# A change to a kernel

A Trainium2 kernel in Tile for eight cores. Each change is traced through the code before it is run; then its result is given, and at the end why.

## The inputs

From the reference program:

~~~python
kernel_name = 'mk_recurrent_d2_jaxref_r8_7eacc9'
~~~

The reference program's inputs, by name, type and shape, before any split over the cores:

~~~text
L0_attn_x: bfloat16 [4, 512, 128]
L0_attn_Wq: bfloat16 [128, 128]
L0_attn_Wk: bfloat16 [128, 128]
L0_attn_Wv: bfloat16 [128, 128]
L0_attn_Wo: bfloat16 [128, 128]
L0_attn_bo: bfloat16 [128]
L0_attn_wk_comp: bfloat16 [16]
L0_attn_wv_comp: bfloat16 [16]
L0_attn_pe: bfloat16 [16, 128]
L0_attn_Wg: bfloat16 [128, 3]
L0_attn_bg: bfloat16 [3]
L0_ffn_W1: bfloat16 [8, 128, 512]
L0_ffn_b1: bfloat16 [8, 512]
L0_ffn_W2: bfloat16 [8, 512, 128]
L0_ffn_b2: bfloat16 [8, 128]
L0_ffn_Wr: bfloat16 [128, 8]
L0_ffn_br: bfloat16 [8]
L1_attn_ln_w: bfloat16 [128]
L1_attn_ln_b: bfloat16 [128]
L1_attn_W_qkv: bfloat16 [128, 384]
L1_attn_b_qkv: bfloat16 [384]
L1_attn_W_proj: bfloat16 [128, 128]
L1_attn_b_proj: bfloat16 [128]
L1_ffn_gate_w: bfloat16 [128, 8]
L1_ffn_gate_b: bfloat16 [8]
L1_ffn_w1: bfloat16 [8, 128, 512]
L1_ffn_b1: bfloat16 [8, 512]
L1_ffn_w2: bfloat16 [8, 512, 128]
L1_ffn_b2: bfloat16 [8, 128]
~~~

## The kernel

This version passes the check below. Parts that the changes do not touch are left out, as marked.

~~~python
import functools
import ml_dtypes
import numpy as np
import concourse.bass as bass
import concourse.tile as tile
from concourse import mybir
from concourse.libnrt import (
    PhysicalAddress,
    get_dma_mask_from_physical,
    logical_to_physical_core_id,
)
F32 = mybir.dt.float32
BF = mybir.dt.bfloat16
U32 = mybir.dt.uint32
AF = mybir.ActivationFunctionType
ALU = mybir.AluOpType
AX = mybir.AxisListType
BIG = 1.0e30
SCALE = float(1.0 / np.sqrt(8.0))
EPS = 1e-5
# ... lines 21 to 27 left out
def _tables():
# ... lines 29 to 52 left out
    ident = np.eye(128, dtype=np.float32)
# ... lines 54 to 71 left out
    cneg = np.tile((-1e-30 * (np.arange(8) + 1))[None, :], (128, 1))
    iota8 = np.tile(np.arange(8)[None, :], (128, 1))
# ... lines 74 to 77 left out
def _ranks(arm):
    base = arm.logical - arm.logical % 8
    phys = [logical_to_physical_core_id(base + q, arm.node_id_4, trn_type="TRN2") for q in range(8)]
    return arm.logical % 8, phys
def _target(arm, rank):
    me, phys = _ranks(arm)
    pa = PhysicalAddress.from_phys(phys[rank], node_id=arm.node_id_4)
    return dict(
        pid=pa.pnc,
        routing_id=pa.rid,
        dma_engine_mask=get_dma_mask_from_physical(int(arm) % 128, phys[rank]),
    )
def kernel(tc, ins, outs):
    nc = tc.nc
    out = outs[0]
    v, sc, g, te = nc.vector, nc.scalar, nc.gpsimd, nc.tensor
# ... lines 94 to 105 left out
    with sb_cm as sb, ps_cm as psp, f_cm as fp, acc_cm as accp:
        cnt = [0]
        def T(shape, dt=BF, name=None):
            cnt[0] += 1
            return sb.tile(list(shape), dt, name=f"{name or 't'}_{cnt[0]}")
        def PS(shape, dt=F32):
            cnt[0] += 1
            return psp.tile(list(shape), dt, name=f"ps_{cnt[0]}", tag="ps")
        def PF(shape, dt=F32):
            cnt[0] += 1
            return fp.tile(list(shape), dt, name=f"pf_{cnt[0]}", tag="pf")
        def ACC(shape, dt=F32):
            cnt[0] += 1
            return accp.tile(list(shape), dt, name=f"acc_{cnt[0]}", tag="acc")
        def mm(o, l, r, start, stop, chk=False):
            return te.matmul(o, l, r, start=start, stop=stop, skip_group_check=not chk)
# ... lines 122 to 125 left out
        sc.dma_start(out=com[:], in_=t_com_a[:, :])
# ... lines 127 to 131 left out
        ident = com[:, 0:128]
# ... lines 133 to 145 left out
        cneg, iota8, kk16 = hf[:, 0:8], hf[:, 8:16], hf[:, 16:32]
        hm32, em32, id8, spos = hf[:, 32:36], hf[:, 36:40], hf[:, 40:48], hf[:, 48:56]
        sc.dma_start(out=W3[:, 256:384], in_=ins["L0_attn_Wv"][:, :])
        W1s, W2s = [], []
# ... lines 150 to 152 left out
        def load_w(L, n1, n2):
# ... lines 154 to 156 left out
            for hh in range(2):
                es = slice(4 * hh, 4 * hh + 4)
                nc.sync.dma_start(
                    out=W2s[L][:, es, :, :], in_=ins[n2][es, :, :].rearrange("e (p c) d -> p e c d", c=4)
# ... lines 161 to 165 left out
        rowb = T([128, 400], BF, "rowb")
        v.memset(rowb[:], 0.0)
        b1t = T([128, 8, 4], BF, "b1t")
        g.dma_start(out=wkv[0:16, 0:1], in_=ins["L0_attn_wk_comp"][:].unsqueeze(1))
        g.dma_start(out=wkv[0:16, 1:2], in_=ins["L0_attn_wv_comp"][:].unsqueeze(1))
        Wgr = T([128, 11], BF, "Wgr")
        g.dma_start(out=Wgr[:, 0:3], in_=ins["L0_attn_Wg"][:, :])
        g.dma_start(out=Wgr[:, 3:11], in_=ins["L0_ffn_Wr"][:, :])
        g.dma_start(out=rowb[0:1, 0:3], in_=ins["L0_attn_bg"][:].unsqueeze(0))
        g.dma_start(out=rowb[0:1, 3:11], in_=ins["L0_ffn_br"][:].unsqueeze(0))
        g.dma_start(out=pe[0:16, :], in_=ins["L0_attn_pe"][:, :])
        g.dma_start(out=b1t[:], in_=ins["L0_ffn_b1"].rearrange("e (p c) -> p e c", c=4))
# ... lines 178 to 184 left out
            in_=t_mask[bass.ds(half, 1), :, :].squeeze(0).rearrange("p (j k) -> p j k", j=8),
        )
        load_w(0, "L0_ffn_W1", "L0_ffn_W2")
        b2pad = T([128, 128], BF, "b2pad")
        g.memset(b2pad[:], 0.0)
        g.dma_start(out=b2pad[0:8, :], in_=ins["L0_ffn_b2"][:, :])
        g.dma_start(out=rowb[0:1, 16:144], in_=ins["L0_attn_bo"][:].unsqueeze(0))
        Wo = T([128, 128], BF, "Wo")
        nc.sync.dma_start(out=Wo[:], in_=ins["L0_attn_Wo"][:, :])
        xo = T([128, 2, 128], BF, "xo")
        nc.sync.dma_start(
            out=xo[:],
# ... lines 197 to 203 stand in the diff
        Wp = T([128, 128], BF, "Wp")
        nc.sync.dma_start(out=Wp[:], in_=ins["L1_attn_W_proj"][:, :])
        lnwb = T([128, 2], BF, "lnwb")
        g.dma_start(out=lnwb[:, 0:1], in_=ins["L1_attn_ln_w"][:].unsqueeze(1))
        g.dma_start(out=lnwb[:, 1:2], in_=ins["L1_attn_ln_b"][:].unsqueeze(1))
        bqk = T([128, 2], BF, "bqk")
        g.dma_start(out=bqk[:], in_=ins["L1_attn_b_qkv"][0:256].rearrange("(k p) -> p k", p=128))
        bv = T([1, 128], BF, "bv")
        g.dma_start(out=bv[:], in_=ins["L1_attn_b_qkv"][256:384].unsqueeze(0))
        gw = T([128, 8], BF, "gw")
        g.dma_start(out=gw[:], in_=ins["L1_ffn_gate_w"][:, :])
        gb = T([128, 8], BF, "gb")
        g.dma_start(out=gb[:], in_=ins["L1_ffn_gate_b"][:].partition_broadcast(128))
        b1o = T([128, 512], BF, "b1o")
        g.memset(b1o[:], 0.0)
        b2o = T([128, 128], BF, "b2o")
        g.memset(b2o[:], 0.0)
        g.dma_start(out=b1o[32:40, :], in_=ins["L1_ffn_b1"][:, :])
        g.dma_start(out=b2o[32:40, :], in_=ins["L1_ffn_b2"][:, :])
        g.dma_start(out=rowb[0:1, 144:272], in_=ins["L1_attn_b_proj"][:].unsqueeze(0))
        onerow = ident[:, 0:1].to_broadcast([128, 128])
        rwp = T([128, 2, 128], BF, "rwp")
        v.memset(rwp[:], 0.0)
# ... lines 227 to 236 left out
        negm0 = [T([128, 4, 32], BF, "negm0") for _ in range(2)]
        for t in range(2):
            v.memset(negm0[t][:], 0.0)
        V1 = T([128, 4, 16, 9], BF, "V1")
        g.memset(V1[:], 1.0)
        negm1 = T([128, 2, 4, 4, 32], BF, "negm1")
        g.memset(negm1[:], 0.0)
        wpad = T([128, 2, 128], BF, "wpad")
        g.memset(wpad[:], 0.0)
        every = [T([128, 7, 128], BF, "every") for _ in range(2)]
        for t in range(2):
            g.memset(every[t][:], 0.0)
        zoth = T([128, 256], BF, "zoth")
        cc_cm = tc.collective(
            replica_groups=GROUPS, shared_outs=[zoth[:], every[0][:], every[1][:]], sems=3
        )
        cc = cc_cm.__enter__()
        def rsqrt(var, rows, scale=1.0, bias=EPS, sgn=-0.5, name="rs"):
            l = T([128, rows], F32, name + "l")
            bt = T([128, 1], F32, name + "b")
            v.memset(bt[:], bias)
            sc.activation(l[:], var, AF.Ln, scale=scale, bias=bt[:])
            r = T([128, rows], F32, name)
            sc.activation(r[:], l[:], AF.Exp, scale=sgn)
            return r, l
# ... lines 262 to 290 left out
        for t in range(4):
            st6 = T([128, 6], F32, "st6")
            v.bn_stats(st6[:], xr[:, t, :])
            v.bn_aggr(mv[:, t, :], st6[:])
        rstd, _ = rsqrt(mv[:, :, 1], 4, name="rstd0")
        for t in range(4):
            v.tensor_scalar(xn[:, t, :], xr[:, t, :], mv[:, t, 0:1], rstd[:, t : t + 1], ALU.subtract, ALU.mult)
        xTp = PS([128, 512], BF)
        for t in range(4):
            te.transpose(xTp[:, 128 * t : 128 * t + 128], xn[:, t, :], ident)
        xnT = T([128, 512], BF, "xnT")
        v.tensor_copy(xnT[:, 256:512], xTp[:, bass.ds(half * 256, 256)])
        v.tensor_copy(xnT[:, 0:256], xTp[:, bass.ds((1 - half) * 256, 256)])
        Gp = PS([128, 4, 80])
        for t in range(4):
            mm(Gp[:, t, 0:72], xn[:, t, :], RT[:, t, :], True, True)
        Gq = PS([128, 8])
        for n_, t in enumerate(range(4)):
            mm(Gq[:], xn[:, t, :], trig[:, t, :], n_ == 0, n_ == 3)
        G = T([128, 8, 4, 8], BF, "G")
        sc.activation(
            G[:],
            Gp[:, :, 0:64].rearrange("p t (f b) -> p f t b", f=8),
            AF.Copy,
        )
        sc.activation(xcs[:, 64:96].rearrange("p (t b) -> p t b", t=4), Gp[:, :, 64:72], AF.Copy)
        Gqs = T([128, 8], BF, "Gqs")
        sc.activation(Gqs[:], Gq[:], AF.Copy)
        Up = PS([128, 4, 32])
        mm(Up[:], W3[:, 128:256], G[:, 0:4, :, :], True, False)
        mm(Up[:], W3s[:, 128:256], G[:, 4:8, :, :], False, True)
        Uq = PS([128, 4])
        mm(Uq[:], W3[:, 0:128], Gqs[:, 0:4], True, False)
        mm(Uq[:], W3s[:, 0:128], Gqs[:, 4:8], False, True)
        Um = T([128, 4, 32], F32, "Um")
        v.tensor_tensor(Um[:], Up[:], fm.unsqueeze(2).to_broadcast([128, 4, 32]), ALU.mult)
        Uqm = T([128, 4], F32, "Uqm")
        v.tensor_tensor(Uqm[:], Uq[:], fm, ALU.mult)
        ckf = T([128, 32], F32, "ckf")
        v.reduce_sum(ckf[:], Um[:].rearrange("p f n -> p n f"), axis=AX.X)
        qsum = T([128, 1], F32, "qsum")
        v.reduce_sum(qsum[:], Uqm[:], axis=AX.X)
        qsb = T([128, 1], BF, "qsb")
# ... lines 334 to 339 stand in the diff
        kp2 = PS([128, 512])
        mm(kp2[:], W3s[:, 128:256], xnT[:], True, True)
        kps = T([128, 2, 512], BF, "kps")
        sc.activation(kps[:, 0, :], kp[:], AF.Copy)
        sc.activation(kps[:, 1, :], kp2[:], AF.Copy)
        qp = PS([128, 2, 256])
        mm(qp[:, 0, :], W3[:, 0:128], xnT[:, 256:512], True, True)
        mm(qp[:, 1, :], W3s[:, 0:128], xnT[:, 256:512], True, True)
        q12 = T([128, 2, 256], BF, "q12")
        v.tensor_tensor(q12[:, 0, :], qp[:, 0, :], Ct[:, 256:512], ALU.mult)
        v.tensor_tensor(q12[:, 1, :], qp[:, 1, :], St[:, 256:512], ALU.mult)
        qT = T([128, 256], BF, "qT")
        v.tensor_tensor(qT[:], q12[:, 0, :], q12[:, 1, :], ALU.add)
        v.tensor_tensor(qk_s[:, 0, :], kps[:, 0, :], Ct, ALU.mult)
        v.tensor_tensor(qk_s[:, 1, :], kps[:, 1, :], St, ALU.mult)
        kT = T([128, 512], BF, "kT")
        v.tensor_tensor(kT[:], qk_s[:, 0, :], qk_s[:, 1, :], ALU.add)
# ... lines 357 to 360 left out
        for c in range(4):
            qv = qT[:].rearrange("p (j q) -> p j q", j=8)
            if c < 2:
                v.tensor_scalar(qbd[:, :, c, :], qv, hm32[:, c : c + 1], None, ALU.mult)
            else:
                sc.activation(qbd[:, :, c, :], qv, AF.Copy, scale=hm32[:, c : c + 1])
        sc.activation(kall[:, :, 64:96], kcs[:, 0:32].unsqueeze(1).to_broadcast([128, 8, 32]), AF.Copy)
        impp = PS([128, 32])
        mm(impp[:], qsb[:].to_broadcast([128, 128]), kcs[:, 0:32], True, True)
# ... lines 370 to 373 left out
        ix8 = T([128, 8], U32, "ix8")
        v.max_index(ix8[:], im8[:], imps[:])
        for i in range(2):
            idx = v.value_load(ix8[0:1, i : i + 1], min_val=0, max_val=31)
            col = (idx * 16 + (1 - half) * 256) % 512
            v.tensor_copy(
                kall[:, :, 96 + 8 * i : 104 + 8 * i],
                kT[:, bass.ds(col, 8)].unsqueeze(1).to_broadcast([128, 8, 8]),
            )
            v.tensor_copy(xcs[:, 96 + 8 * i : 104 + 8 * i], xnT[:, bass.ds(col, 8)])
# ... lines 384 to 386 left out
        v.scalar_tensor_tensor(
            pos[:],
            ixf[:].unsqueeze(2).to_broadcast([128, 2, 8]),
            16.0,
            kk16.rearrange("p (i k) -> p i k", i=2),
            ALU.mult,
            ALU.add,
        )
        v.tensor_tensor(
            msk2[:, :, 96:112],
            pos[:].rearrange("p i k -> p (i k)").unsqueeze(1).to_broadcast([128, 8, 16]),
            spos.unsqueeze(2).to_broadcast([128, 8, 16]),
            ALU.is_gt,
        )
        for hh in range(2):
            vp = PS([64, 4, 128])
            for k in range(4):
                j = 4 * hh + k
                mm(vp[:, k, :], xnT[:, 224 + 32 * j : 288 + 32 * j], W3[:, 256:384], True, True)
            sc.activation(
                Vw[:, 4 * hh : 4 * hh + 4, :, 0:8],
                vp[:].rearrange("p j (h d) -> p j h d", h=16),
                AF.Copy,
            )
        vcp = PS([128, 128])
        mm(vcp[:], xcs[:], W3[:, 256:384], True, False)
# ... lines 413 to 445 stand in the diff
        w1, w2 = W1s[0], W2s[0]
        w1v = w1[:].rearrange("p e (q c) -> p e q c", c=4)
        def ffn0_up(e):
            for c2 in range(2):
                hp = PF([128, 2, 256])
                for k in range(2):
                    c = 2 * c2 + k
                    mm(hp[:, k, :], w1v[:, e, :, c], xnT[:, 256:512], True, True)
                    sc.activation(hT[:, e, c, :], hp[:, k, :], AF.Relu, bias=b1f[:, e, c : c + 1])
        def ffn0_down(eh):
            for t in range(2):
                yp = PF([128, 4, 128])
                for k in range(4):
                    e = 4 * eh + k
                    for c in range(4):
                        mm(yp[:, k, :], hT[:, e, c, 128 * t : 128 * t + 128], w2[:, e, c, :], c == 0, c == 3)
                es = slice(4 * eh, 4 * eh + 4)
                v.tensor_tensor(
                    ys0[:, t, es, :],
                    yp[:],
                    rwp[:, t, es].unsqueeze(2).to_broadcast([128, 4, 128]),
                    ALU.mult,
                )
        def ffn0_sum():
            for t in range(2):
                mm(y0[:, t, :], rwT[:, 128 * t : 128 * t + 128], b2pad[:], t == 0, False)
            for t in range(2):
                for e in range(8):
                    mm(y0[:, t, :], ident, ys0[:, t, e, :], False, e == 7)
        gmx = T([128, 2], F32, "gmx")
        v.reduce_max(gmx[:], glg[:], axis=AX.X)
        v.tensor_tensor(glg[:], glg[:], gmx[:].unsqueeze(2).to_broadcast([128, 2, 3]), ALU.subtract)
        gex = T([128, 2, 3], F32, "gex")
        sc.activation(gex[:], glg[:], AF.Exp)
        gsm = T([128, 2], F32, "gsm")
        v.reduce_sum(gsm[:], gex[:], axis=AX.X)
        v.reciprocal(gsm[:], gsm[:])
        gat = T([128, 2, 3], F32, "gat")
        v.tensor_tensor(gat[:], gex[:], gsm[:].unsqueeze(2).to_broadcast([128, 2, 3]), ALU.mult)
        oT = T([128, 256], BF, "oT")
        PTs = []
        def l0_rows(t):
            R = T([128, 4, 4, 7], F32, "R")
            G4 = [slice(32 * i, 32 * i + 32) for i in range(4)]
            rps = [PS([128, 4, 112]) for _ in range(4)]
# ... lines 491 to 514 left out
            nTp = PS([128, 128], BF)
# ... lines 516 to 519 left out
        def l0_exp(t, nT):
            PT = T([112, 4, 4, 4, 32], BF, "PT")
            G4 = [slice(32 * i, 32 * i + 32) for i in range(4)]
            tps = [PS([112, 4, 128]) for _ in range(4)]
# ... lines 524 to 533 left out
            for i in range(4):
                sc.activation(
# ... lines 536 to 538 left out
                    scale=SCALE,
                )
            return PT
        def l0_pv(t, PT):
            ow = ACC([128, 16, 9])
            ocs = PS([128, 16, 18])
            for i in range(4):
                for c in range(4):
                    h = 4 * i + c
                    for k in range(4):
                        j = 4 * t + k
                        Q = slice(32 * k, 32 * k + 32)
                        te.matmul(
                            ow[Q, h, :], PT[0:64, i, k, c, :], Vw[:, j, h, :], start=True, stop=True,
                            skip_group_check=True, tile_position=(0, 32 * k),
                        )
                        te.matmul(
                            ocs[Q, h, :], PT[64:112, i, k, c, :], Vcs[64:112, h, :], start=True, stop=True,
                            skip_group_check=True, tile_position=(64, 32 * k),
                        )
            den = T([128, 3, 16], F32, "den")
            ocv = ocs[:].rearrange("p h (s k) -> p s h k", s=2)
            v.tensor_scalar(den[:, 0:2, :], ocv[:, :, :, 8], 1e-30, None, ALU.max)
            v.tensor_scalar(den[:, 2, :], ow[:, :, 8], 1e-30, None, ALU.max)
            v.reciprocal(den[:], den[:])
            v.tensor_tensor(
                den[:], den[:], gat[:, t, :].unsqueeze(2).to_broadcast([128, 3, 16]), ALU.mult
            )
            o3 = T([128, 3, 16, 8], BF, "o3")
            v.tensor_tensor(
                o3[:, 0:2], ocv[:, :, :, 0:8], den[:, 0:2].unsqueeze(3).to_broadcast([128, 2, 16, 8]), ALU.mult
            )
            v.tensor_tensor(
                o3[:, 2], ow[:, :, 0:8], den[:, 2].unsqueeze(2).to_broadcast([128, 16, 8]), ALU.mult
            )
            o01 = T([128, 128], BF, "o01")
            fl = o3[:].rearrange("p s h d -> p s (h d)")
            v.tensor_tensor(o01[:], fl[:, 0], fl[:, 1], ALU.add)
            v.tensor_tensor(o01[:], o01[:], fl[:, 2], ALU.add)
            oTp = PS([128, 128], BF)
            te.transpose(oTp[:], o01[:], ident)
            v.tensor_copy(oT[:, 128 * t : 128 * t + 128], oTp[:])
            s0 = PS([128, 128])
            mm(s0[:], oT[:, 128 * t : 128 * t + 128], Wo[:], True, False)
            mm(s0[:], onerow, rowb[:, 16:144], False, True)
            return s0
        def silu(src, name):
            e1 = T([128, 2, 128], F32, name + "e")
            yc = T([128, 2, 128], F32, name + "y")
            v.tensor_scalar(yc[:], src, -40.0, None, ALU.max)
            sc.activation(e1[:], yc[:], AF.Exp, scale=-1.0)
            sc.activation(e1[:], e1[:], AF.Ln, bias=1.0)
            sc.activation(e1[:], e1[:], AF.Exp, scale=-1.0)
            gt = T([128, 2, 128], F32, name + "g")
            v.tensor_tensor(gt[:], e1[:], src, ALU.mult)
            return gt
        nT0 = l0_rows(0)
# ... lines 596 to 640 stand in the diff
        g.tensor_scalar(Wl[:], Wqkv[:], lnw32[:], None, ALU.mult)
        bcp = PS([128, 2])
        for k in range(2):
            mm(bcp[:, k : k + 1], Wqkv[:, 128 * k : 128 * k + 128], lnwb[:, 1:2], True, True)
        bcol = T([128, 2], F32, "bcol")
        v.tensor_tensor(bcol[:], bcp[:], bqk[:], ALU.add)
        bqm = T([128, 4], F32, "bqm")
        v.tensor_scalar(bqm[:], hm32, bcol[:, 0:1], None, ALU.mult)
# ... lines 649 to 863 stand in the diff
        for t in range(2):
            nc.sync.dma_start(out=of[128 * t : 128 * t + 128, :], in_=res[t][:])
            nc.sync.dma_start(out=rest[:, :, t, :], in_=every[t][:])
~~~

## The check

Each version is built for the chip and then run in the instruction-level simulator with its race detector on. The run must end, and the outputs must be finite and agree with the reference within bounds. A version can fail by a data race, a semaphore race, a deadlock, NaN or inf, wrong values, a read of memory that it has not written, or a refusal by the build. The simulator fills memory that was never written with NaN and refuses most reads of bytes that still belong to an earlier tile. Tile gives a tile its slot at its first write; tiles of one tag take their slots in the order in which the code first writes them, while other ready work may be reordered; a deadlock over slots is found when the kernel is built.

## Change 1, to the kernel above

~~~diff
--- before.py
+++ after.py
@@ -197,7 +197,7 @@
             in_=x_in[0, bass.ds(half * 256, 256), :].rearrange("(t p) d -> p t d", p=128),
         )
         b1f = T([128, 8, 4], F32, "b1f")
-        v.tensor_copy(b1f[:], b1t[:])
+        g.tensor_copy(b1f[:], b1t[:])
         Wqkv = T([128, 384], BF, "Wqkv")
         nc.sync.dma_start(out=Wqkv[:], in_=ins["L1_attn_W_qkv"][:, :])
         load_w(1, "L1_ffn_w1", "L1_ffn_w2")
@@ -334,6 +334,33 @@
         v.tensor_copy(qsb[:], qsum[:])
         kcs = T([128, 48], BF, "kcs")
         v.tensor_scalar(kcs[:, 0:32], ckf[:], pecs[:], None, ALU.add)
+        lgp = PF([128, 2, 11])
+        for t in range(2):
+            mm(lgp[:, t, :], xnT[:, 256 + 128 * t : 384 + 128 * t], Wgr[:], True, False)
+            mm(lgp[:, t, :], onerow, rowb[:, 0:11], False, True)
+        sr = T([128, 2, 8], F32, "sr")
+        v.tensor_tensor(sr[:], lgp[:, :, 3:11], cneg.unsqueeze(1).to_broadcast([128, 2, 8]), ALU.max)
+        glg = T([128, 2, 3], F32, "glg")
+        v.tensor_copy(glg[:], lgp[:, :, 0:3])
+        m8 = T([128, 2, 8], F32, "m8")
+        for t in range(2):
+            v.max(m8[:, t, :], sr[:, t, :])
+        rmask = T([128, 2, 8], F32, "rmask")
+        v.tensor_tensor(rmask[:], sr[:], m8[:, :, 1:2].to_broadcast([128, 2, 8]), ALU.is_ge)
+        rd = T([128, 2, 8], F32, "rd")
+        v.tensor_tensor(rd[:], sr[:], m8[:, :, 0:1].to_broadcast([128, 2, 8]), ALU.subtract)
+        rex = T([128, 2, 8], F32, "rex")
+        sc.activation(rex[:], rd[:], AF.Exp)
+        v.tensor_tensor(rex[:], rex[:], rmask[:], ALU.mult)
+        rsum = T([128, 2], F32, "rsum")
+        v.reduce_sum(rsum[:], rex[:], axis=AX.X)
+        v.reciprocal(rsum[:], rsum[:])
+        v.tensor_tensor(rwp[:, :, 0:8], rex[:], rsum[:].unsqueeze(2).to_broadcast([128, 2, 8]), ALU.mult)
+        rwTp = PF([128, 256], BF)
+        for t in range(2):
+            te.transpose(rwTp[:, 128 * t : 128 * t + 128], rwp[:, t, :], ident)
+        rwT = T([128, 256], BF, "rwT")
+        v.tensor_copy(rwT[:], rwTp[:])
         qk_s = T([128, 2, 512], BF, "k12")
         kp = PS([128, 512])
         mm(kp[:], W3[:, 128:256], xnT[:], True, True)
@@ -413,33 +440,6 @@
         mm(vcp[:], wvp[:], pe[:], False, True)
         v.tensor_copy(Vcs[64:96, :, 0:8], vcp[64:96, :].rearrange("p (h d) -> p h d", h=16))
         v.tensor_copy(Vcs[96:112, :, 9:17], vcp[96:112, :].rearrange("p (h d) -> p h d", h=16))
-        lgp = PS([128, 2, 11])
-        for t in range(2):
-            mm(lgp[:, t, :], xnT[:, 256 + 128 * t : 384 + 128 * t], Wgr[:], True, False)
-            mm(lgp[:, t, :], onerow, rowb[:, 0:11], False, True)
-        sr = T([128, 2, 8], F32, "sr")
-        v.tensor_tensor(sr[:], lgp[:, :, 3:11], cneg.unsqueeze(1).to_broadcast([128, 2, 8]), ALU.max)
-        glg = T([128, 2, 3], F32, "glg")
-        v.tensor_copy(glg[:], lgp[:, :, 0:3])
-        m8 = T([128, 2, 8], F32, "m8")
-        for t in range(2):
-            v.max(m8[:, t, :], sr[:, t, :])
-        rmask = T([128, 2, 8], F32, "rmask")
-        v.tensor_tensor(rmask[:], sr[:], m8[:, :, 1:2].to_broadcast([128, 2, 8]), ALU.is_ge)
-        rd = T([128, 2, 8], F32, "rd")
-        v.tensor_tensor(rd[:], sr[:], m8[:, :, 0:1].to_broadcast([128, 2, 8]), ALU.subtract)
-        rex = T([128, 2, 8], F32, "rex")
-        sc.activation(rex[:], rd[:], AF.Exp)
-        v.tensor_tensor(rex[:], rex[:], rmask[:], ALU.mult)
-        rsum = T([128, 2], F32, "rsum")
-        v.reduce_sum(rsum[:], rex[:], axis=AX.X)
-        v.reciprocal(rsum[:], rsum[:])
-        v.tensor_tensor(rwp[:, :, 0:8], rex[:], rsum[:].unsqueeze(2).to_broadcast([128, 2, 8]), ALU.mult)
-        rwTp = PS([128, 256], BF)
-        for t in range(2):
-            te.transpose(rwTp[:, 128 * t : 128 * t + 128], rwp[:, t, :], ident)
-        rwT = T([128, 256], BF, "rwT")
-        v.tensor_copy(rwT[:], rwTp[:])
         y0 = ACC([128, 2, 128])
         hT = T([128, 8, 4, 256], BF, "hT0")
         ys0 = T([128, 2, 8, 128], BF, "ys0")
@@ -596,45 +596,6 @@
         nT1 = l0_rows(1)
         PT0 = l0_exp(0, nT0)
         PT1 = l0_exp(1, nT1)
-        s0s = [l0_pv(t, PT) for t, PT in ((0, PT0), (1, PT1))]
-        for e in range(8):
-            ffn0_up(e)
-            if e == 4:
-                ffn0_down(0)
-        ffn0_down(1)
-        ffn0_sum()
-        g0 = silu(y0[:], "g0")
-        x1 = T([128, 2, 128], F32, "x1")
-        for t in range(2):
-            tmp = T([128, 128], F32, "tmp")
-            v.tensor_tensor(tmp[:], g0[:, t, :], s0s[t][:], ALU.mult)
-            v.tensor_tensor(x1[:, t, :], tmp[:], xo[:, t, :], ALU.add)
-        mv1 = T([128, 2, 2], F32, "mv1")
-        for t in range(2):
-            st6 = T([128, 6], F32, "st6b")
-            v.bn_stats(st6[:], x1[:, t, :])
-            v.bn_aggr(mv1[:, t, :], st6[:])
-        rs, lrs = rsqrt(mv1[:, :, 1], 2, scale=1.0 + EPS, bias=EPS * EPS, name="rs1")
-        rstd1, _ = rsqrt(mv1[:, :, 1], 2, name="rstd1")
-        irs = T([128, 2], F32, "irs")
-        sc.activation(irs[:], lrs[:], AF.Exp, scale=0.5)
-        ir2 = T([128, 2], F32, "ir2")
-        v.tensor_tensor(ir2[:], irs[:], rstd1[:], ALU.mult)
-        zn = T([128, 2, 128], BF, "zn")
-        z = T([128, 2, 128], F32, "z")
-        for t in range(2):
-            v.tensor_scalar(zn[:, t, :], x1[:, t, :], mv1[:, t, 0:1], rs[:, t : t + 1], ALU.subtract, ALU.mult)
-        zTp = PS([128, 256], BF)
-        for t in range(2):
-            te.transpose(zTp[:, 128 * t : 128 * t + 128], zn[:, t, :], ident)
-        zT = T([128, 256], BF, "zT")
-        v.tensor_copy(zT[:], zTp[:])
-        for t in range(2):
-            v.tensor_scalar(z[:, t, :], x1[:, t, :], mv1[:, t, 0:1], rstd1[:, t : t + 1], ALU.subtract, ALU.mult)
-        for arm in tc.SwitchCoreId([mybir.EngineType.Pool], n=256):
-            me, _ = _ranks(arm)
-            cc.remote_dma(zoth[:], zT[:], remote_sem=cc.sems[0], **_target(arm, me ^ 1))
-            cc.wait_inc(cc.sems[0], 16, acquire=[zoth[:]])
         Wl = T([128, 384], BF, "Wl")
         lnw32 = T([128, 1], F32, "lnw32")
         g.tensor_copy(lnw32[:], lnwb[:, 0:1])
@@ -649,215 +610,331 @@
         bvp = PS([1, 128])
         mm(bvp[:], lnwb[:, 1:2], Wqkv[:, 256:384], True, True)
         v.tensor_tensor(rowb[0:1, 272:400], bvp[:], bv[:], ALU.add)
-        qp1 = PS([128, 256])
-        mm(qp1[:], Wl[:, 0:128], zT[:], True, True)
-        qb1 = T([128, 4, 256], BF, "qb1")
-        for c in range(4):
-            sc.activation(
-                qb1[:, c, :], qp1[:], AF.Identity, bias=bqm[:, c : c + 1], scale=hm32[:, c : c + 1]
+        s0s = [l0_pv(t, PT) for t, PT in ((0, PT0), (1, PT1))]
+        for e in range(8):
+            ffn0_up(e)
+            if e == 4:
+                ffn0_down(0)
+        ffn0_down(1)
+        ffn0_sum()
+        g0 = silu(y0[:], "g0")
+        x1 = T([128, 2, 128], F32, "x1")
+        for t in range(2):
+            tmp = T([128, 128], F32, "tmp")
+            v.tensor_tensor(tmp[:], g0[:, t, :], s0s[t][:], ALU.mult)
+            v.tensor_tensor(x1[:, t, :], tmp[:], xo[:, t, :], ALU.add)
+        def l1():
+            mv1 = T([128, 2, 2], F32, "mv1")
+            for t in range(2):
+                st6 = T([128, 6], F32, "st6b")
+                v.bn_stats(st6[:], x1[:, t, :])
+                v.bn_aggr(mv1[:, t, :], st6[:])
+            rs, lrs = rsqrt(mv1[:, :, 1], 2, scale=1.0 + EPS, bias=EPS * EPS, name="rs1")
+            rstd1, _ = rsqrt(mv1[:, :, 1], 2, name="rstd1")
+            irs = T([128, 2], F32, "irs")
+            sc.activation(irs[:], lrs[:], AF.Exp, scale=0.5)
+            ir2 = T([128, 2], F32, "ir2")
+            v.tensor_tensor(ir2[:], irs[:], rstd1[:], ALU.mult)
+            zn = T([128, 2, 128], BF, "zn")
+            z = T([128, 2, 128], F32, "z")
+            for t in range(2):
+                v.tensor_scalar(zn[:, t, :], x1[:, t, :], mv1[:, t, 0:1], rs[:, t : t + 1], ALU.subtract, ALU.mult)
+            zTp = PS([128, 256], BF)
+            for t in range(2):
+                te.transpose(zTp[:, 128 * t : 128 * t + 128], zn[:, t, :], ident)
+            zT = T([128, 256], BF, "zT")
+            v.tensor_copy(zT[:], zTp[:])
+            for t in range(2):
+                g.tensor_scalar(z[:, t, :], x1[:, t, :], mv1[:, t, 0:1], rstd1[:, t : t + 1], ALU.subtract, ALU.mult)
+            for arm in tc.SwitchCoreId([mybir.EngineType.Pool], n=256):
+                me, _ = _ranks(arm)
+                cc.remote_dma(zoth[:], zT[:], remote_sem=cc.sems[0], **_target(arm, me ^ 1))
+                cc.wait_inc(cc.sems[0], 16, acquire=[zoth[:]])
+            lp = PS([128, 2, 8])
+            for t in range(2):
+                mm(lp[:, t, :], zT[:, 128 * t : 128 * t + 128], gw[:], True, True)
+            qp1 = PS([128, 256])
+            mm(qp1[:], Wl[:, 0:128], zT[:], True, True)
+            qb1 = T([128, 4, 256], BF, "qb1")
+            def qmask(c):
+                sc.activation(
+                    qb1[:, c, :], qp1[:], AF.Identity, bias=bqm[:, c : c + 1], scale=hm32[:, c : c + 1]
+                )
+            k1 = T([128, 512], BF, "k1")
+            k1x = T([128, 4, 512], BF, "k1x")
+            def kproj(src, o):
+                kp_ = PS([128, 256])
+                mm(kp_[:], Wl[:, 128:256], src, True, True)
+                sc.activation(k1[:, 256 * o : 256 * o + 256], kp_[:], AF.Identity, bias=bcol[:, 1:2])
+                ks = slice(256 * o, 256 * o + 256)
+                for c in range(4):
+                    g.tensor_scalar(
+                        k1x[:, c, ks], k1[:, ks], hm32[:, c : c + 1], em32[:, c : c + 1], ALU.mult, ALU.add
+                    )
+            def vproj(src, o):
+                vp_ = PS([128, 2, 128])
+                for t in range(2):
+                    mm(vp_[:, t, :], src[:, 128 * t : 128 * t + 128], Wl[:, 256:384], True, False)
+                    mm(vp_[:, t, :], onerow, rowb[:, 272:400], False, True)
+                sc.activation(
+                    V1[:, 2 * o : 2 * o + 2, :, 0:8], vp_[:].rearrange("p t (h d) -> p t h d", h=16), AF.Copy
+                )
+            lg = T([128, 2, 8], F32, "lg")
+            for t in range(2):
+                v.scalar_tensor_tensor(lg[:, t, :], lp[:, t, :], ir2[:, t : t + 1], gb[:], ALU.mult, ALU.add)
+            n8 = T([128, 2, 8], F32, "n8")
+            i8 = T([128, 2, 8], U32, "i8")
+            for t in range(2):
+                v.max(n8[:, t, :], lg[:, t, :])
+                v.max_index(i8[:, t, :], n8[:, t, :], lg[:, t, :])
+            ld = T([128, 2, 8], F32, "ld")
+            v.tensor_tensor(ld[:], lg[:], n8[:, :, 0:1].to_broadcast([128, 2, 8]), ALU.subtract)
+            qmask(0)
+            kproj(zT[:], 0)
+            lex = T([128, 2, 8], F32, "lex")
+            sc.activation(lex[:], ld[:], AF.Exp)
+            d2 = T([128, 2], F32, "d2")
+            v.tensor_tensor(d2[:], n8[:, :, 1], n8[:, :, 0], ALU.subtract)
+            p2 = T([128, 2], F32, "p2")
+            sc.activation(p2[:], d2[:], AF.Exp)
+            lsum = T([128, 2], F32, "lsum")
+            v.reduce_sum(lsum[:], lex[:], axis=AX.X)
+            v.reciprocal(lsum[:], lsum[:])
+            i2f = T([128, 2, 2], F32, "i2f")
+            v.tensor_copy(i2f[:], i8[:, :, 0:2])
+            dif = T([128, 2], F32, "dif")
+            v.tensor_tensor(dif[:], i2f[:, :, 1], i2f[:, :, 0], ALU.subtract)
+            v.tensor_scalar(dif[:], dif[:], 0.0, None, ALU.max)
+            v.tensor_scalar(p2[:], p2[:], 0.0, None, ALU.is_gt)
+            v.tensor_tensor(dif[:], dif[:], p2[:], ALU.mult)
+            v.tensor_tensor(dif[:], dif[:], i2f[:, :, 0], ALU.add)
+            oh = T([128, 2, 8], F32, "oh")
+            v.tensor_tensor(
+                oh[:],
+                iota8.unsqueeze(1).to_broadcast([128, 2, 8]),
+                dif[:].unsqueeze(2).to_broadcast([128, 2, 8]),
+                ALU.is_equal,
             )
-        k1 = T([128, 512], BF, "k1")
-        k1x = T([128, 4, 512], BF, "k1x")
-        def kv1(src, o):
-            kp_ = PS([128, 256])
-            mm(kp_[:], Wl[:, 128:256], src, True, True)
-            sc.activation(k1[:, 256 * o : 256 * o + 256], kp_[:], AF.Identity, bias=bcol[:, 1:2])
-            for c in range(4):
-                eng = g if c % 2 or o == 0 else v
-                ks = slice(256 * o, 256 * o + 256)
-                eng.tensor_scalar(
-                    k1x[:, c, ks], k1[:, ks], hm32[:, c : c + 1], em32[:, c : c + 1], ALU.mult, ALU.add
+            v.tensor_copy(wpad[:, :, 32:40], oh[:])
+            v.tensor_tensor(lsum[:], lsum[:], ir2[:], ALU.mult)
+            v.tensor_tensor(lex[:], lex[:], oh[:], ALU.mult)
+            v.tensor_tensor(
+                wpad[:, :, 0:8], lex[:], lsum[:].unsqueeze(2).to_broadcast([128, 2, 8]), ALU.mult
+            )
+            vproj(zT[:], 0)
+            warm = ACC([128, 512])
+            for _ in range(6):
+                mm(warm[:], ident, k1[:, 0:256].unsqueeze(1).to_broadcast([128, 2, 256]), True, True)
+            wTp = PS([128, 256], BF)
+            for t in range(2):
+                te.transpose(wTp[:, 128 * t : 128 * t + 128], wpad[:, t, :], ident)
+            wT = T([128, 256], BF, "wT")
+            v.tensor_copy(wT[:], wTp[:])
+            qmask(1)
+            xe1 = T([128, 8, 256], BF, "xe1")
+            for e2 in (1, 0, 3, 2):
+                bp_ = PF([128, 2, 256])
+                for k in range(2):
+                    e = 2 * e2 + k
+                    mm(bp_[:, k, :], ident[:, e : e + 1].to_broadcast([128, 128]), wT[:], True, True)
+                src, eng = bp_, v
+                if e2 % 2:
+                    src, eng = T([128, 2, 256], BF, "wb"), g
+                    sc.activation(src[:], bp_[:], AF.Copy)
+                eng.tensor_tensor(
+                    xe1[:, 2 * e2 : 2 * e2 + 2, :],
+                    src[:],
+                    zT[:].unsqueeze(1).to_broadcast([128, 2, 256]),
+                    ALU.mult,
                 )
-            vp_ = PS([128, 2, 128])
-            for t in range(2):
-                mm(vp_[:, t, :], src[:, 128 * t : 128 * t + 128], Wl[:, 256:384], True, False)
-                mm(vp_[:, t, :], onerow, rowb[:, 272:400], False, True)
-            sc.activation(
-                V1[:, 2 * o : 2 * o + 2, :, 0:8], vp_[:].rearrange("p t (h d) -> p t h d", h=16), AF.Copy
-            )
-        kv1(zT[:], 0)
-        lp = PS([128, 2, 8])
-        for t in range(2):
-            mm(lp[:, t, :], zT[:, 128 * t : 128 * t + 128], gw[:], True, True)
-        lg = T([128, 2, 8], F32, "lg")
-        for t in range(2):
-            v.scalar_tensor_tensor(lg[:, t, :], lp[:, t, :], ir2[:, t : t + 1], gb[:], ALU.mult, ALU.add)
-        n8 = T([128, 2, 8], F32, "n8")
-        i8 = T([128, 2, 8], U32, "i8")
-        for t in range(2):
-            v.max(n8[:, t, :], lg[:, t, :])
-            v.max_index(i8[:, t, :], n8[:, t, :], lg[:, t, :])
-        ld = T([128, 2, 8], F32, "ld")
-        v.tensor_tensor(ld[:], lg[:], n8[:, :, 0:1].to_broadcast([128, 2, 8]), ALU.subtract)
-        lex = T([128, 2, 8], F32, "lex")
-        sc.activation(lex[:], ld[:], AF.Exp)
-        d2 = T([128, 2], F32, "d2")
-        v.tensor_tensor(d2[:], n8[:, :, 1], n8[:, :, 0], ALU.subtract)
-        p2 = T([128, 2], F32, "p2")
-        sc.activation(p2[:], d2[:], AF.Exp)
-        lsum = T([128, 2], F32, "lsum")
-        v.reduce_sum(lsum[:], lex[:], axis=AX.X)
-        v.reciprocal(lsum[:], lsum[:])
-        i2f = T([128, 2, 2], F32, "i2f")
-        v.tensor_copy(i2f[:], i8[:, :, 0:2])
-        dif = T([128, 2], F32, "dif")
-        v.tensor_tensor(dif[:], i2f[:, :, 1], i2f[:, :, 0], ALU.subtract)
-        v.tensor_scalar(dif[:], dif[:], 0.0, None, ALU.max)
-        v.tensor_scalar(p2[:], p2[:], 0.0, None, ALU.is_gt)
-        v.tensor_tensor(dif[:], dif[:], p2[:], ALU.mult)
-        v.tensor_tensor(dif[:], dif[:], i2f[:, :, 0], ALU.add)
-        oh = T([128, 2, 8], F32, "oh")
-        v.tensor_tensor(
-            oh[:],
-            iota8.unsqueeze(1).to_broadcast([128, 2, 8]),
-            dif[:].unsqueeze(2).to_broadcast([128, 2, 8]),
-            ALU.is_equal,
-        )
-        v.tensor_copy(wpad[:, :, 32:40], oh[:])
-        v.tensor_tensor(lsum[:], lsum[:], ir2[:], ALU.mult)
-        v.tensor_tensor(lex[:], lex[:], oh[:], ALU.mult)
-        v.tensor_tensor(
-            wpad[:, :, 0:8], lex[:], lsum[:].unsqueeze(2).to_broadcast([128, 2, 8]), ALU.mult
-        )
-        wTp = PS([128, 256], BF)
-        for t in range(2):
-            te.transpose(wTp[:, 128 * t : 128 * t + 128], wpad[:, t, :], ident)
-        wT = T([128, 256], BF, "wT")
-        v.tensor_copy(wT[:], wTp[:])
-        kv1(zoth[:], 1)
-        res = [T([128, 128], BF, "res") for _ in range(2)]
-        def l1_rows(t, c):
-            row = (8 * c + 8) % 32
-            rps = [PS([128, 512]) for _ in range(4)]
-            for i in range(4):
+            kproj(zoth[:], 1)
+            qmask(2)
+            qmask(3)
+            res = [T([128, 128], BF, "res") for _ in range(2)]
+            w1, w2 = W1s[1], W2s[1]
+            w1v1 = w1[:].rearrange("p e (q c) -> p e q c", c=4)
+            b1ov = b1o[:].rearrange("p (q c) -> p q c", c=4)
+            hT1 = T([128, 4, 256], BF, "hT1")
+            ys = T([128, 2, 8, 128], BF, "ys")
+            us = [(t, c) for t in range(2) for c in range(4)]
+            rps, qxs, PTs1, os_, hps, ysr = {}, {}, {}, {}, {}, {}
+            def R(u, i):
+                t, c = us[u]
                 P = slice(32 * i, 32 * i + 32)
-                mm(rps[i][:], qb1[P, c, 128 * t : 128 * t + 128], k1[P, :], True, True)
-            for i in range(4):
+                rps[u, i] = PS([128, 512])
+                mm(rps[u, i][:], qb1[P, c, 128 * t : 128 * t + 128], k1[P, :], True, True)
+            def r(u, i):
+                t, c = us[u]
+                row = (8 * c + 8) % 32
                 with nc.allow_low_precision(reason="softmax shift"):
-                    v.tensor_reduce(negm1[:, t, c, i, row : row + 1], rps[i][:], AX.X, ALU.max, negate=True)
-            nTp = PS([128, 128], BF)
-            te.transpose(nTp[:], negm1[:, t, c].rearrange("p i r -> p (i r)"), ident)
-            qx = T([128, 128], BF, "qx")
-            v.tensor_tensor(qx[:], nTp[:], qb1[:, c, 128 * t : 128 * t + 128], ALU.add)
-            return qx
-        def l1_exp(t, c, qx):
-            PT = T([128, 4, 4, 128], BF, "PT1")
-            for i2 in range(2):
+                    v.tensor_reduce(negm1[:, t, c, i, row : row + 1], rps[u, i][:], AX.X, ALU.max, negate=True)
+            def TR(u):
+                t, c = us[u]
+                qxs[u] = PS([128, 128], BF)
+                te.transpose(qxs[u][:], negm1[:, t, c].rearrange("p i r -> p (i r)"), ident)
+            def QX(u):
+                t, c = us[u]
+                qx = T([128, 128], BF, "qx")
+                v.tensor_tensor(qx[:], qxs[u][:], qb1[:, c, 128 * t : 128 * t + 128], ALU.add)
+                qxs[u] = qx
+            def E(u, i2):
+                t, c = us[u]
+                if i2 == 0:
+                    PTs1[u] = T([128, 4, 4, 128], BF, "PT1")
+                PT, qx = PTs1[u], qxs[u]
                 tps = [PF([128, 4, 128]) for _ in range(2)]
                 for kt in range(4):
                     for k in range(2):
                         i = 2 * i2 + k
                         P = slice(32 * i, 32 * i + 32)
-                        mm(
-                            tps[k][:, kt, :], k1x[P, c, 128 * kt : 128 * kt + 128], qx[P, :], kt == 0, kt == 3
-                        )
+                        mm(tps[k][:, kt, :], k1x[P, c, 128 * kt : 128 * kt + 128], qx[P, :], kt == 0, kt == 3)
                 for k in range(2):
                     sc.activation(PT[:, 2 * i2 + k, :, :], tps[k][:], AF.Exp, scale=SCALE)
-            return PT
-        def l1_pv(c, PT, o):
-            for i in range(4):
-                h = 4 * i + c
-                for kt in range(4):
-                    mm(o[:, h, :], PT[:, i, kt, :], V1[:, kt, h, :], kt == 0, kt == 3)
-        def l1_out(t, o):
-            rc = T([128, 16], F32, "rc")
-            v.reciprocal(rc[:], o[:, :, 8])
-            on = T([128, 128], BF, "on")
-            v.tensor_tensor(
-                on[:].rearrange("p (h d) -> p h d", h=16),
-                o[:, :, 0:8],
-                rc[:].unsqueeze(2).to_broadcast([128, 16, 8]),
-                ALU.mult,
-            )
-            oTp = PS([128, 128], BF)
-            te.transpose(oTp[:], on[:], ident)
-            oT1 = T([128, 128], BF, "oT1")
-            v.tensor_copy(oT1[:], oTp[:])
-            sp = PS([128, 128])
-            mm(sp[:], oT1[:], Wp[:], True, False)
-            mm(sp[:], onerow, rowb[:, 144:272], False, True)
-            s1 = T([128, 128], F32, "s1")
-            v.tensor_tensor(s1[:], z[:, t, :], sp[:], ALU.add)
-            v.tensor_tensor(s1[:], s1[:], g1[:, t, :], ALU.mult)
-            v.tensor_tensor(res[t][:], s1[:], x1[:, t, :], ALU.add)
-            for arm in tc.SwitchCoreId([mybir.EngineType.Pool], n=256):
-                me, phys = _ranks(arm)
-                if me != 0:
-                    cc.remote_dma(
-                        every[t][:, me - 1, :], res[t][:], remote_sem=cc.sems[1 + t], **_target(arm, 0)
-                    )
-                else:
-                    n_in = sum(
-                        get_dma_mask_from_physical(phys[q], phys[0]).bit_count() for q in range(1, 8)
-                    )
-                    cc.wait_inc(cc.sems[1 + t], n_in, acquire=[every[t][:]])
-        us = [(t, c) for t in range(2) for c in range(4)]
-        os_ = [ACC([128, 16, 9]), None]
-        qxs = {0: l1_rows(*us[0]), 1: l1_rows(*us[1])}
-        xe1 = T([128, 8, 256], BF, "xe1")
-        for e2 in range(4):
-            bp_ = PF([128, 2, 256])
-            for k in range(2):
-                e = 2 * e2 + k
-                mm(bp_[:, k, :], ident[:, e : e + 1].to_broadcast([128, 128]), wT[:], True, True)
-            src, eng = bp_, v
-            if e2 % 2:
-                src, eng = T([128, 2, 256], BF, "wb"), g
-                sc.activation(src[:], bp_[:], AF.Copy)
-            eng.tensor_tensor(
-                xe1[:, 2 * e2 : 2 * e2 + 2, :],
-                src[:],
-                zT[:].unsqueeze(1).to_broadcast([128, 2, 256]),
-                ALU.mult,
-            )
-        w1, w2 = W1s[1], W2s[1]
-        w1v1 = w1[:].rearrange("p e (q c) -> p e q c", c=4)
-        b1ov = b1o[:].rearrange("p (q c) -> p q c", c=4)
-        hT1 = T([128, 4, 256], BF, "hT1")
-        for c2 in range(2):
-            hp = PF([128, 2, 256])
-            for k in range(2):
-                c = 2 * c2 + k
+            def V(u):
+                t, c = us[u]
+                if c == 0:
+                    os_[t] = ACC([128, 16, 9])
+                for i in range(4):
+                    h = 4 * i + c
+                    for kt in range(4):
+                        mm(os_[t][:, h, :], PTs1[u][:, i, kt, :], V1[:, kt, h, :], kt == 0, kt == 3)
+            def up(c):
+                if c % 2 == 0:
+                    hps[0] = ACC([128, 2, 256])
+                hp, k = hps[0], c % 2
                 for e in range(8):
                     mm(hp[:, k, :], w1v1[:, e, :, c], xe1[:, e, :], e == 0, False)
                 mm(hp[:, k, :], b1ov[:, :, c], wT[:], False, True)
-            sc.activation(hT1[:, 2 * c2 : 2 * c2 + 2, :], hp[:], AF.Relu)
-        y1 = ACC([128, 2, 128])
-        ys = T([128, 2, 8, 128], BF, "ys")
-        for t in range(2):
-            for eh in range(2):
-                yp = PF([128, 4, 128])
+            def up_ev(c):
+                sc.activation(hT1[:, c - 1 : c + 1, :], hps[0][:], AF.Relu)
+            def down(t, eh):
+                ysr[0] = ACC([128, 4, 128])
                 for c in range(4):
                     mm(
-                        yp[:],
+                        ysr[0][:],
                         hT1[:, c, 128 * t : 128 * t + 128],
                         w2[:, 4 * eh : 4 * eh + 4, c, :],
                         c == 0,
                         c == 3,
                     )
-                ysr = T([128, 4, 128], BF, "ysr")
-                sc.activation(ysr[:], yp[:], AF.Copy)
+            def down_ev(t, eh):
+                yr = T([128, 4, 128], BF, "ysr")
+                sc.activation(yr[:], ysr[0][:], AF.Copy)
                 g.tensor_tensor(
                     ys[:, t, 4 * eh : 4 * eh + 4, :],
-                    ysr[:],
+                    yr[:],
                     oh[:, t, 4 * eh : 4 * eh + 4].unsqueeze(2).to_broadcast([128, 4, 128]),
                     ALU.mult,
                 )
-        for t in range(2):
-            mm(y1[:, t, :], wT[:, 128 * t : 128 * t + 128], b2o[:], t == 0, False)
-        for t in range(2):
-            for e in range(8):
-                mm(y1[:, t, :], ident, ys[:, t, e, :], False, e == 7)
-        g1 = silu(y1[:], "g1")
-        for n, (t, c) in enumerate(us):
-            PT = l1_exp(t, c, qxs[n])
-            if n + 2 < 8:
-                qxs[n + 2] = l1_rows(*us[n + 2])
-            if n == 4:
-                os_[1] = ACC([128, 16, 9])
-            l1_pv(c, PT, os_[t])
-            if c == 3:
-                l1_out(t, os_[t])
+            def ysum():
+                y1 = ACC([128, 2, 128])
+                for t in range(2):
+                    mm(y1[:, t, :], wT[:, 128 * t : 128 * t + 128], b2o[:], t == 0, False)
+                for t in range(2):
+                    for e in range(8):
+                        mm(y1[:, t, :], ident, ys[:, t, e, :], False, e == 7)
+                return y1
+            oTs, sps = {}, {}
+            def out_norm(t):
+                o = os_[t]
+                rc = T([128, 16], F32, "rc")
+                v.reciprocal(rc[:], o[:, :, 8])
+                on = T([128, 128], BF, "on")
+                v.tensor_tensor(
+                    on[:].rearrange("p (h d) -> p h d", h=16),
+                    o[:, :, 0:8],
+                    rc[:].unsqueeze(2).to_broadcast([128, 16, 8]),
+                    ALU.mult,
+                )
+                return on
+            def out_proj(t, on):
+                oTp = PS([128, 128], BF)
+                te.transpose(oTp[:], on[:], ident)
+                oT1 = T([128, 128], BF, "oT1")
+                v.tensor_copy(oT1[:], oTp[:])
+                sp = PS([128, 128])
+                mm(sp[:], onerow, rowb[:, 144:272], True, False)
+                mm(sp[:], oT1[:], Wp[:], False, True)
+                s1 = T([128, 128], F32, "s1")
+                v.tensor_tensor(s1[:], z[:, t, :], sp[:], ALU.add)
+                return s1
+            def out_fin(t, s1, g1):
+                v.tensor_tensor(s1[:], s1[:], g1[:, t, :], ALU.mult)
+                v.tensor_tensor(res[t][:], s1[:], x1[:, t, :], ALU.add)
+                for arm in tc.SwitchCoreId([mybir.EngineType.Pool], n=256):
+                    me, phys = _ranks(arm)
+                    if me != 0:
+                        cc.remote_dma(
+                            every[t][:, me - 1, :], res[t][:], remote_sem=cc.sems[1 + t], **_target(arm, 0)
+                        )
+                    else:
+                        n_in = sum(
+                            get_dma_mask_from_physical(phys[q], phys[0]).bit_count() for q in range(1, 8)
+                        )
+                        cc.wait_inc(cc.sems[1 + t], n_in, acquire=[every[t][:]])
+            for i in range(4):
+                R(0, i)
+            vproj(zoth[:], 1)
+            upF = {0: (0, 1), 1: (2,), 2: (3,)}
+            dnF = {3: (0, 0), 4: (0, 1), 5: (1, 0), 6: (1, 1)}
+            for u in range(8):
+                if u >= 2:
+                    V(u - 2)
+                if u >= 1:
+                    TR(u - 1)
+                for c in upF.get(u, ()):
+                    up(c)
+                if u in dnF:
+                    down(*dnF[u])
+                if u == 7:
+                    y1 = ysum()
+                r(u, 0)
+                r(u, 1)
+                if u >= 1:
+                    QX(u - 1)
+                r(u, 2)
+                r(u, 3)
+                if u < 7:
+                    R(u + 1, 0)
+                    R(u + 1, 1)
+                if u >= 1:
+                    E(u - 1, 0)
+                for c in upF.get(u, ()):
+                    if c % 2:
+                        up_ev(c)
+                if u in dnF:
+                    down_ev(*dnF[u])
+                if u < 7:
+                    R(u + 1, 2)
+                    R(u + 1, 3)
+                if u >= 1:
+                    E(u - 1, 1)
+                if u == 5:
+                    on0 = out_norm(0)
+                if u == 6:
+                    s1_0 = out_proj(0, on0)
+            V(6)
+            TR(7)
+            e1 = T([128, 2, 128], F32, "g1e")
+            yc = T([128, 2, 128], F32, "g1y")
+            v.tensor_scalar(yc[:], y1[:], -40.0, None, ALU.max)
+            QX(7)
+            sc.activation(e1[:], yc[:], AF.Exp, scale=-1.0)
+            sc.activation(e1[:], e1[:], AF.Ln, bias=1.0)
+            sc.activation(e1[:], e1[:], AF.Exp, scale=-1.0)
+            g1 = T([128, 2, 128], F32, "g1g")
+            v.tensor_tensor(g1[:], e1[:], y1[:], ALU.mult)
+            E(7, 0)
+            E(7, 1)
+            out_fin(0, s1_0, g1)
+            V(7)
+            on1 = out_norm(1)
+            out_fin(1, out_proj(1, on1), g1)
+            return res
+        with tc.manual_schedule(
+            engines={mybir.EngineType.PE, mybir.EngineType.Activation, mybir.EngineType.DVE}
+        ):
+            res = l1()
         cc_cm.__exit__(None, None, None)
         of = out[:, :, :].rearrange("b s d -> (b s) d")
         rest = of[256:2048, :].rearrange("(r t p) d -> p r t d", p=128, t=2)
~~~

### Trace

1. The hunks in order.
 - Hunk 1: `b1f` is cast by `g.tensor_copy` instead of `v`; both tiles are in SBUF.
 - Hunks 2 and 3: the routing block (`lgp` to `rwT`) moves up to just after `kcs`; `lgp` and `rwTp` go from tag `ps` to tag `pf`.
 - Hunk 4: the old code from the l0 attention outputs to `cc.wait_inc(cc.sems[0], ...)` leaves its place.
 - Hunk 5: the `Wl`/`bcp`/`bvp` block now precedes `l0_pv`. Everything after `x1` becomes `l1()`, traced under `tc.manual_schedule` for PE, Activation and DVE. Within it the units `R, r, TR, QX, E, V, up, down` are interleaved by hand. `warm`, `hps` and `ysr` use tag `acc`, `bp_` and `tps` use `pf`, and `R`, `TR`, `oTp`, `sp` use `ps`. Semaphores 0, 1 and 2 keep their uses.

2. Hunk 1. `b1t` is written by an earlier `g.dma_start(out=b1t[:], ...)`. GpSimd reads and writes SBUF only here, so the operand is legal. `b1f` is read later by `sc.activation(hT..., bias=b1f[...])`, an ordinary tracked dependence.

3. Routing block. It reads `xnT`, `Wgr`, `rowb[:, 0:11]`, `onerow`, `cneg`, `rwp` and `ident`, all written above the new place. `lgp` is 88 bytes per partition and `rwTp` 512, each within one bank. Each `t` is start then accumulate, with no foreign start between the two as written. The block's readers release both `pf` tiles before the `hp` tiles need them. `rwT` still precedes `ffn0_sum`, and `glg` still precedes `gmx`. Nothing wrong shows here.

4. `Wl` block. `bcp` and `bvp` come before the two `s0` tiles are held. `bqm`, `bcol` and `rowb[0:1, 272:400]` are written before `qmask`, `kproj` and `vproj` read them.

5. Names in `l1`. `w1, w2, e1, yc, res, g1` are local, and the outer `ffn0_up` and `ffn0_down` close over the outer `w1v` and `w2`. `y1` is assigned at `u == 7`, before its use after the loop; `on0` at 5 and `s1_0` at 6. No unbound name.

6. First exchange. `remote_dma` of `zT` precedes `wait_inc(cc.sems[0], 16, acquire=[zoth[:]])` on Pool, and `kproj(zoth[:], 1)` follows in the trace. `z` moves to `g.tensor_scalar` with SBUF operands only. Does the fixed PE order block on the remote data before the local send? `zT` needs only `zTp`, which is earlier, so no.

7. PSUM supply. The pool creation lines are left out, so the split is not printed. The Trainium skill gives 8 banks of 2 KiB per partition. A PSUM tile is padded to a bank, and `PS([128, 512])` in fp32 is exactly one. So the buffers of `ps`, `pf` and `acc` sum to at most 8. The needs can be bounded from the code.

8. Need of `pf`. `E` makes two `PF` tiles, and the loop `for kt` / `for k` writes `tps[0]`, `tps[1]`, `tps[0]`, ... with PE order fixed. `tps[0]` is not finished when `tps[1]` gets its first write, so `pf` needs at least 2.

9. Need of `acc`. `upF` is `{0: (0, 1), 1: (2,), 2: (3,)}`. At u=1 `up(2)` first-writes a new `hps[0]`. At u=2 PE runs `V(0)`, whose `os_[0] = ACC(...)` gets its first write, and only then `up(3)`, which completes that `hp`; `up_ev(3)` reads it later still. Two tiles are live, so `acc` needs at least 2. With 2 the rest fits: `os_[0]` with each `ysr` at u=3 to 5, released by `out_norm(0)` at the end of u=5; `os_[1]` with the last `ysr` at u=6; `os_[1]` with `y1` at u=7. Hence `ps` has at most 8 - 2 - 2 = 4.

10. `ps` before the loop, with 4 slots. `qp1` is held until `qmask(3)`; `kp_`, `vp_` and `wTp` have readers that come without waiting for a later PE tile. `R(0, 0..3)` then takes all four. `vproj(zoth[:], 1)` needs a fifth tile: does it stall? `r(0, 0)` is next on DVE and depends only on `R(0, 0)`, so it frees a slot and PE goes on.

11. u=1, first trip with a transpose. `R(1, 0..3)` hold four slots, and `TR(0)` needs one. The DVE head is `r(1, 0)`, which needs only `R(1, 0)`; its release serves `TR(0)`. DVE then does `r(1, 1)`, `QX(0)`, `r(1, 2)`, `r(1, 3)`. `R(2, 0)`, `R(2, 1)` and `R(2, 2)` take the slots freed by `r(1, 1)` to `r(1, 3)`, and `R(2, 3)` takes the one freed by `QX(0)`. The trip ends with all four slots held by `R(2, *)`. It is tight but moving.

12. A middle trip, u=3, is the same: enter with `R(3, *)` in four slots, `TR(2)` after `r(3, 0)`, leave with `R(4, *)`. `down(0, 0)` is in `acc` and adds nothing to `ps`. At u=5 `out_norm(0)` uses only `os_[0]` and SBUF.

13. u=6. Enter with `R(6, *)`. `TR(5)` takes the slot of `r(6, 0)`; `R(7, 0)`, `R(7, 1)` and `R(7, 2)` take those of `r(6, 1)` to `r(6, 3)`; `R(7, 3)` takes the one freed by `QX(5)`. After `E(5, 1)` the line `if u == 6:` runs `s1_0 = out_proj(0, on0)`. Its first line is `oTp = PS([128, 128], BF)`, written by `te.transpose(oTp[:], on[:], ident)`: a fifth `ps` tile. Which instruction can free one? Only the readers of `R(7, *)`, that is `r(7, 0..3)`.

14. Those readers stand in the u=7 trip on DVE. Ahead of them in DVE's fixed order is `v.tensor_copy(oT1[:], oTp[:])` from the same `out_proj`. That copy waits for the transpose, the transpose waits for a slot, and the slot waits for `r(7, 0)`, which sits behind the copy. Unlike step 11, the release is not at the DVE head. The add `s1 = z + sp` is also ahead of `r(7, 0)`. The cycle closes.

15. Could another split escape? Five `ps` buffers leave three for `pf` and `acc` together. Then either `pf` has one, and PE sticks in `E` at step 8, or `acc` has one, and PE sticks at `V(0)` before `up(3)`: `os_[0]` waits for `hp` to be evacuated, which waits for `up(3)` behind it on PE. Each split of 8 banks stops. One escape is DVE being reordered, which `manual_schedule` over DVE is there to forbid.

16. Remaining places. `out_proj(1, ...)` after `V(7)` has free `ps` slots. `y1` uses start only at `t == 0`, which clears the bank's bits; `t == 1` then overwrites, so the sums are sound. `warm` is never read. `sems[1 + t]` stay separate per `t`.

17. Weighing. Nothing in the moved code points to a race or wrong value. The slot cycle at u=6 depends on order and counts alone, so it would be met when the build allocates slots, before any simulation. The forecast is a deadlock; the remaining doubt is the unprinted pool lines and how strictly the manual order is kept.

Verdict before the run: it deadlocks (chance of passing: 10 in 100).

### Result

The version deadlocked.

~~~text
concourse.bass_interp.DeadlockException: Deadlock detected!
Tile ps_318_2188 (needed by I-2189, InstMatmult from kernel.py::852) is waiting for a slot of tag 'ps' of pool 'ps' (bufs=4); all of that tag's slots are held by ps_308_2152, ps_309_2154, ps_314_2172, ps_315_2174.
If the tiles on a line above must be live at the same time, raise bufs= for their tag or give some of them another tag.
Core 0, ins I-2191, InstTensorCopy from kernel.py::854 deadlocked waiting for instruction I-2189, InstMatmult from kernel.py::852 to complete in instruction I-2191
Core 0, ins I-2193, InstMatmult from kernel.py::121 deadlocked waiting for instruction I-2189, InstMatmult from kernel.py::852 to start in instruction I-2193
Core 0, ins I-2194, InstMatmult from kernel.py::121 deadlocked waiting for instruction I-2191, InstTensorCopy from kernel.py::854 to complete in instruction I-2194
Core 0, ins I-2194, InstMatmult from kernel.py::121 deadlocked waiting for instruction I-2189, InstMatmult from kernel.py::852 to start in instruction I-2194
Core 0, ins I-2194, InstMatmult from kernel.py::121 deadlocked waiting for instruction I-2193, InstMatmult from kernel.py::121 to start in instruction I-2194
Core 0, ins I-2196, InstTensorTensor from kernel.py::859 deadlocked waiting for instruction I-2194, InstMatmult from kernel.py::121 to complete in instruction I-2196
Core 0, ins I-2196, InstTensorTensor from kernel.py::859 deadlocked waiting for instruction I-2189, InstMatmult from kernel.py::852 to start in instruction I-2196
Core 0, ins I-2196, InstTensorTensor from kernel.py::859 deadlocked waiting for instruction I-2191, InstTensorCopy from kernel.py::854 to start in instruction I-2196
Core 0, ins I-2197, InstMatmult from kernel.py::121 deadlocked waiting for instruction I-2194, InstMatmult from kernel.py::121 to start in instruction I-2197
Core 0, ins I-2198, InstMatmult from kernel.py::121 deadlocked waiting for instruction I-2197, 
~~~

## Trying a fix

Steps 13 and 14 found this. The waiting ps_318_2188 is `oTp`, the four holders are `R(7, *)`, and I-2191 is the `oT1` copy queued ahead of `r(7, 0..3)`. The projection has to follow those reads; the end of trip 7 does, and other placements are sound.

~~~diff
--- before.py
+++ after.py
@@ -912,5 +912,5 @@
                 if u == 5:
                     on0 = out_norm(0)
-                if u == 6:
+                if u == 7:
                     s1_0 = out_proj(0, on0)
             V(6)
~~~

At the end of trip 7, `r(7, 0..3)` and `QX(6)` precede the projection on DVE and no `R(8, *)` exists, so `oTp` and `sp` find free `ps` slots. `TR(7)` then needs one more, also free. `s1_0` is assigned before `out_fin(0, s1_0, g1)`. The `acc` need stays at two, `os_[1]` and `y1`. The remaining risk is a race or wrong value in the large rewrite that the build deadlock hid. Chance of passing: 83 in 100.

The patched version passed the check.

The patched version passed, so the run confirms that the slot cycle is gone and that the build deadlock hid no second fault that the check finds; it was not run on a chip. The patch cures the fault for the check. It gives up doing the first projection one trip earlier. Calling it in trip 6 before `R(u + 1, 2)` would also leave slots for `oTp` and `sp`; that was not run. So the sentence above that the projection has to follow those reads is too strict: that holds only once all four `R(7, *)` tiles have taken their slots, and then only for as many of those reads as free the slots that it needs.

## Why change 1 failed

The rule that decides the case comes from the code's fixed order and the slot count in the message: when every slot of a tag is held, the read that frees one must be able to run before any instruction that waits for the new tile. Under `manual_schedule` DVE cannot take a later read first.

In the original kernel `l1_rows` wrote the reductions of its four tiles inside itself, ahead of `l1_out`, so the reads that free those slots stood ahead of the projection in the code.

On a chip. The build stops while the instructions are being ordered, so no program exists and nothing reaches a chip.

The trace in hindsight. The forecast was right, and steps 13 and 14 decided it. One detail is off: step 13 says "`R(7, 3)` takes the one freed by `QX(5)`", and step 11 gives `QX(0)`'s slot to `R(2, 3)` in the same way. But `QX(u - 1)` stands before `r(u, 2)` on DVE, so its slot comes free second of the four that `R` uses, not last. The count of four stays.

Steps 7 to 9 bounded `ps` at 4 without the left-out pool lines, and bufs=4 in the message confirms that number. The deadlock also agrees with a DVE order that is kept as written. The other splits weighed in step 15 were not run. The patched version moves only the call of `out_proj(0, on0)`, which bears out that its place was the fault.

To carry over. When a change fixes engine order by hand and prefetches tiles that fill a tag, check each later tile of that tag: the reader that frees a slot must not stand, on a fixed-order engine, behind a consumer of the tile that waits for the slot.
